# A change to a kernel

A Trainium2 kernel in raw Bass for eight cores. Each change is traced through the code before it is run; then its result is given, and at the end why.

## The inputs

From the reference program:

~~~python
kernel_name = 'mk_hybrid_d1_jaxref_r8_c9af60'
~~~

The reference program's inputs, by name, type and shape, before any split over the cores:

~~~text
L0_attn_a_hidden_states: float32 [8, 256, 128]
L0_attn_a_in_proj_w: float32 [512, 128]
L0_attn_a_conv_w: float32 [256, 1, 4]
L0_attn_a_conv_b: float32 [256]
L0_attn_a_A_log: float32 [4]
L0_attn_a_dt_w: float32 [4, 256]
L0_attn_a_dt_b: float32 [4]
L0_attn_a_B_w: float32 [256, 256]
L0_attn_a_C_w: float32 [256, 256]
L0_attn_a_D: float32 [4]
L0_attn_a_ln_w: float32 [256]
L0_attn_a_ln_b: float32 [256]
L0_attn_a_out_proj_w: float32 [128, 256]
L0_attn_b_W_DQ: float32 [64, 8]
L0_attn_b_W_UQ: float32 [8, 64]
L0_attn_b_W_DKV: float32 [128, 8]
L0_attn_b_W_UKV: float32 [16, 128]
L0_attn_b_W_QR: float32 [64, 8]
L0_attn_b_W_KR: float32 [64, 8]
L0_attn_b_W_O: float32 [8, 8]
L0_attn_b_q_norm_w: float32 [8]
L0_attn_b_k_norm_w: float32 [8]
L0_ffn_shared_w1: float32 [512, 128]
L0_ffn_shared_w2: float32 [128, 512]
L0_ffn_experts_w1: float32 [8, 512, 128]
L0_ffn_experts_w2: float32 [8, 128, 512]
L0_ffn_gate_w: float32 [8, 128]
~~~

## The kernel

This version passes the check below. Parts that the changes do not touch are left out, as marked.

~~~python
from contextlib import ExitStack
import numpy as np
import concourse.bass as bass
from concourse import mybir
F32 = mybir.dt.float32
F32R = mybir.dt.float32r
BF16 = mybir.dt.bfloat16
U32 = mybir.dt.uint32
I32 = mybir.dt.int32
ALU = mybir.AluOpType
ACT = mybir.ActivationFunctionType
AX = mybir.AxisListType
CORES = 8
P = 128
LN_EPS = 1e-5
RMS_EPS = 1.1920929e-07
MASKED = -1e30
def hybrid_kernel(nc, x, front_w, mamba_w, moe_w, latent_w, low_w, w_o_t, out):
    C, D = x.shape[1], x.shape[2]
    T = C * P
# ... lines 21 to 26 stand in the diff
    H = 16
    HD = D // H
    HG = 4
    NG = H // HG
    TILES = NG * C
    NSEC = 4
# ... lines 33 to 37 left out
    assert C == 2 and D == P and HALF == T and NE == 8
    with ExitStack() as ctx:
        def sb(name, shape, dt=F32, stack=ctx):
            return stack.enter_context(nc.sbuf_tensor(name, shape, dt))
        def sem(name):
            return ctx.enter_context(nc.semaphore(name))
        PS = ctx.enter_context(nc.psum_tensor("PS", [P, 8, 512], F32))
        X = sb("X", [P, C, D])
        ident = sb("ident", [P, 2 * P])
# ... lines 47 to 49 left out
        xn = sb("xn", [P, C, D])
# ... lines 51 to 62 left out
        latent_s = sb("latent_s", [P, 3 * HD])
        low_s = sb("low_s", [64, 4 * HD])
        w_o_s = sb("w_o_s", [HD, HD])
# ... lines 66 to 70 left out
        conv_w_s = field(front_s, KI * TAPS).rearrange("p (k t) -> p k t", k=KI)
        conv_b_s = field(front_s, KI)
        skip_s = field(front_s, KI)
        at[0] = 0
        dt_w_s = field(mamba_s, KI * NH).rearrange("p (k h) -> p k h", k=KI)
        bc_s = field(mamba_s, 2 * KI * DI)
        w_out_s = field(mamba_s, KI * D).rearrange("p (k n) -> p k n", k=KI)
        gate_w_s = field(mamba_s, NE)
        a_log_s, dt_b_s = (field(mamba_s, NH) for _ in range(2))
        ln_ws_s, ln_bs_s = (field(mamba_s, KI) for _ in range(2))
        qn_s, kn_s = (field(mamba_s, HD) for _ in range(2))
        small = sb("small", [HD, NSEC * HD])
        av = sb("av", [HD, HD])
        rep8 = sb("rep8", [HD, H, HD])
        wa_rep = sb("wa_rep", [P, NSEC * HD])
        w_all = sb("w_all", [P, NSEC, HG, HD])
# ... lines 87 to 105 left out
        mamba = ExitStack()
        raw = sb("raw", [P, 1 + NE, 2, HID], stack=mamba)
        xn_t = sb("xn_t", [P, TAPS - 1 + T], stack=mamba)
        w_tap = sb("w_tap", [P, TAPS, P], stack=mamba)
        conv_o = sb("conv_o", [P, T], stack=mamba)
        xs_t = sb("xs_t", [P, KI, T], stack=mamba)
# ... lines 112 to 122 stand in the diff
        dec = sb("dec", [P, NH, DEC], stack=mamba)
        mix = sb("mix", [P, NH, DEC], stack=mamba)
        yst = sb("yst", [P, C, 6], stack=mamba)
        ymv = sb("ymv", [P, C, 2], stack=mamba)
        ylg = sb("ylg", [P, C], stack=mamba)
        yrs = sb("yrs", [P, C], stack=mamba)
        gated = sb("gated", [P, C, DI], stack=mamba)
        g_t = sb("g_t", [P, C, DI], stack=mamba)
        mamba.close()
# ... lines 132 to 151 left out
        s_x = sem("s_x"); s_front = sem("s_front"); s_mw = sem("s_mw"); s_aw = sem("s_aw"); s_out = sem("s_out")
        s_raw = [sem(f"s_raw{k}") for k in range(1 + NE)]
        s_hi_a = sem("s_hi_a"); s_w_lo = sem("s_w_lo")
        s_const = sem("s_const"); s_ident = sem("s_ident"); s_rep = sem("s_rep"); s_head_in = sem("s_head_in")
        s_mv = sem("s_mv"); s_ln_lg = sem("s_ln_lg"); s_rs = sem("s_rs"); s_xn = sem("s_xn")
        s_stats = sem("s_stats"); s_x1 = sem("s_x1")
        s_zero = sem("s_zero"); s_xn_ps = sem("s_xn_ps"); s_xnt_a = sem("s_xnt_a"); s_xnt_d = sem("s_xnt_d")
        s_xc_ps = sem("s_xc_ps"); s_z_ps = sem("s_z_ps");
# ... lines 160 to 168 stand in the diff
        s_ob_ps = sem("s_ob_ps"); s_gated = sem("s_gated"); s_gt_ps = sem("s_gt_ps"); s_gt = sem("s_gt"); s_gt_d = sem("s_gt_d"); s_o_ps = sem("s_o_ps")
        s_ss = sem("s_ss"); s_sslg = sem("s_sslg"); s_rr = sem("s_rr")
        def pair(name):
            return [sem(f"{name}{m}") for m in range(2)]
        m_xt_ps = sem("m_xt_ps"); m_xh = pair("m_xh"); m_xl = sem("m_xl"); m_xt = pair("m_xt")
        m_lg_ps = sem("m_lg_ps"); m_lg = pair("m_lg"); m_gap = pair("m_gap"); m_th = pair("m_th")
        m_gates = pair("m_gates"); m_gates_ps = sem("m_gates_ps"); m_gates_t = pair("m_gates_t")
# ... lines 176 to 178 left out
        s_aw_ps = sem("s_aw_ps"); s_small = sem("s_small"); s_qrow = sem("s_qrow"); s_small2 = sem("s_small2")
        s_wrep = sem("s_wrep"); s_wall = sem("s_wall"); s_rowk = sem("s_rowk"); s_pads = sem("s_pads")
        s_xa_ps = sem("s_xa_ps"); s_xat = sem("s_xat"); s_qkvm_ps = sem("s_qkvm_ps"); s_sq = sem("s_sq"); s_kw = sem("s_kw")
        s_v = sem("s_v"); s_k2 = sem("s_k2"); s_q1 = sem("s_q1"); s_qhi = sem("s_qhi")
        s_qlo = sem("s_qlo"); s_khi = sem("s_khi"); s_klo = sem("s_klo"); s_kt_ps = sem("s_kt_ps"); s_qt_ps = sem("s_qt_ps")
        s_qt = sem("s_qt"); s_kz_a = sem("s_kz_a"); s_kz_d = sem("s_kz_d"); s_kt = sem("s_kt"); s_kz_p = sem("s_kz_p")
        s_seen = sem("s_seen"); s_m_ps = sem("s_m_ps"); s_max = sem("s_max")
        s_nm = sem("s_nm"); s_q2_ps = sem("s_q2_ps"); s_q2 = sem("s_q2"); s_e_ps = sem("s_e_ps"); s_exp = sem("s_exp")
        s_pv = sem("s_pv"); s_ot = sem("s_ot"); s_ot_d = sem("s_ot_d");
        s_ox = sem("s_ox"); s_or = sem("s_or"); s_div = sem("s_div")
        block = ctx.enter_context(nc.Block())
        EARLY = 4
        def rows(c):
            return slice(c * P, (c + 1) * P)
# ... lines 193 to 198 left out
        def chunks(n):
            return [slice(0, 2 * T)] if n < UNITS - 1 else [slice(0, T), slice(T, 2 * T)]
        def whole(n, cols):
            return PS[:, n % RING, cols] if n < UNITS - 1 else h_last[:, cols]
# ... lines 203 to 211 stand in the diff
        picked = picks[:, 32:32 + C * NE].rearrange("p (c e) -> p c e", c=C)
        ln_rs = [PS[:, 3 - c, 511:512] for c in range(C)]
        turned = PS[:, 6:6 + C, 0:P]
        def projected(bank, n):
            return PS[:, bank:bank + n, :].rearrange("p i (c n) -> p (i c) n", c=C)[:, :, 0:NSEC * HG * HD]
# ... lines 217 to 223 left out
        def wide(t, b, n):
            return part(t, b).rearrange("p t j e -> p (t j) e").unsqueeze(2).broadcast_to((P, TILES // 2 * HG, n, HD))
        @block.sync
        def _(sp):
            sp.dma_start(X[0:P // 2, :, :], x[0:P // 2]).then_inc(s_x, 16)
            sp.dma_start(front_s[0:P // 2, :], front_w[0:P // 2]).then_inc(s_front, 16)
            for dst, src in ((latent_s, latent_w), (low_s, low_w), (w_o_s, w_o_t)):
                sp.dma_start(dst[:, :], src).then_inc(s_aw, 16)
            sp.dma_start(mamba_s[:, :], mamba_w).then_inc(s_mw, 16)
            for k in range(1 + NE):
                sp.dma_start(raw[:, k, :, :], moe_w[k]).then_inc(s_raw[k], 16)
            for m in range(2):
# ... lines 236 to 238 left out
                for i, (e0, e1) in enumerate(((0, 2), (2, NE))):
                    sp.dma_start(gates_b[:, e0:e1, :].rearrange("p e t -> p (e t)"),
                                 gates_d[m][C * e0:C * e1, :].rearrange("(o j) p -> o (j p)", o=1)
                                 .broadcast_to((P, (e1 - e0) * T))).then_inc(m_gb[i][m], 16)
            sp.wait_ge(m_res[1], 1)
            sp.dma_start(out[:, 0, :], X[:, 0, :]).then_inc(s_out, 16)
            sp.wait_ge(s_out, 16 * C)
        @block.gpsimd
        def _(pool):
            def take_low(k, part):
                pool.wait_ge(s_hi_a, 2 * k + part + 1)
                pool.tensor_tensor(w_lo[:, k, part, :], raw[:, k, part, :], w_hi[:, k, part, :].bitcast(F32),
                                   ALU.subtract).then_inc(s_w_lo, 1)
            def constants():
                pool.memset(ident[:, :], 0.0).then_inc(s_const, 1)
                pool.wait_ge(s_const, 1)
                pool.affine_select(out=ident[:, 0:P], in_=ident[:, 0:P], compare_op=ALU.not_equal, fill=1.0,
# ... lines 256 to 258 left out
                pool.tensor_copy(rep8[:, :, :], ident[0:HD, 0:HD].unsqueeze(1).broadcast_to((HD, H, HD))).then_inc(s_rep, 1)
# ... lines 260 to 266 left out
                pool.tensor_tensor(head_in[:, :], head_of[:, 0:2 * HG], head_of[:, 2 * HG:H], ALU.add).then_inc(s_head_in, 1)
                pool.wait_ge(s_head_in, 1)
                pool.tensor_tensor(head_in[:, 0:HG], head_in[:, 0:HG], head_in[:, HG:2 * HG], ALU.add).then_inc(s_head_in, 1)
            def masks():
# ... lines 271 to 276 left out
                pool.affine_select(out=mask_st[:, :, :], in_=mask_st[:, :, :], compare_op=ALU.is_ge, fill=MASKED,
                                   base=0, pattern=[[0, 4], [1, P]], channel_multiplier=-1).then_inc(s_const, 1)
                pool.tensor_copy(ident_b[:, :], ident[:, 0:P]).then_inc(s_const, 1)
            def mamba_weights():
# ... lines 281 to 294 stand in the diff
                pool.tensor_tensor(w_all[:, :, :, :], wa_rep[:, :].rearrange("p (s e) -> p s e", s=NSEC).unsqueeze(2)
                                   .broadcast_to((P, NSEC, HG, HD)),
                                   head_in[:, 0:HG].unsqueeze(1).unsqueeze(3).broadcast_to((P, NSEC, HG, HD)),
                                   ALU.mult).then_inc(s_wall, 1)
# ... lines 299 to 313 left out
            def hide_future(g):
                pairs = [[0, HG], [1, P]]
                for c, at_ in enumerate((0, T)):
                    pool.wait_ge(s_exp, 2 * g + c + 1)
                    pool.affine_select(out=probs[:, g % 3, :, at_:at_ + P], in_=probs[:, g % 3, :, at_:at_ + P],
# ... lines 319 to 332 stand in the diff
            late_keys()
            pool.wait_ge(s_kz_p, HG)
            for g in range(NG - 1):
                hide_future(g)
        @block.scalar
        def _(act):
# ... lines 339 to 346 left out
            def round_high(k, part):
                act.wait_ge(s_raw[k], 16)
                act.copy(w_hi[:, k, part, :], raw[:, k, part, :]).then_inc(s_hi_a, 1)
            def mamba_act():
                act.dma_start(X[P // 2:P, :, :], x[P // 2:P]).then_inc(s_x, 16)
# ... lines 352 to 355 left out
                act.copy(xn_t[:, TAPS - 1:TAPS - 1 + P], PS[:, 0, 0:P]).then_inc(s_xnt_a, 1)
# ... lines 357 to 359 left out
                act.activation(xs_t[:, 0, :], PS[:, 2, 0:T], ACT.Silu, bias=conv_b_s[:, 0:1]).then_inc(s_xs, 1)
                act.wait_ge(s_tap, TAPS)
                act.activation(xs_t[:, 1, :], conv_o[:, :], ACT.Silu).then_inc(s_xs, 1)
# ... lines 363 to 365 left out
                act.wait_ge(s_nabs, 1)
                act.activation(u[:, :, :], nabs[:, :, :], ACT.Exp).then_inc(s_u, 1)
                act.wait_ge(s_u, 1)
                act.activation(lg[:, :, :], u[:, :, :], ACT.Ln, bias=1.0).then_inc(s_lg, 1)
                act.wait_ge(s_mw, 16)
                act.activation(ea[:, :], a_log_s, ACT.Exp).then_inc(s_ea, 1)
                act.wait_ge(s_la, 1)
# ... lines 373 to 382 stand in the diff
                    act.copy(c_t[:, k, :], PS[:, (1, 7)[k], 0:T]).then_inc(s_ct, 1)
                for k in range(1, EARLY):
                    for part in range(2):
                        round_high(k, part)
                def turned_gate(c):
                    act.wait_ge(s_zt_ps, c + 1)
                    act.copy(z_t[:, c, :], PS[:, 5 + c, 0:DI]).then_inc(s_zt, 1)
                turned_gate(0)
                act.wait_ge(s_gt_ps, 1)
                act.copy(g_t[:, 0, :], PS[:, 2, 0:DI]).then_inc(s_gt, 1)
                turned_gate(1)
                act.wait_ge(s_ymv, C)
# ... lines 395 to 407 stand in the diff
                    ln_root(3)
                    act.preload_act_table(ACT.Silu)
                def hidden(n):
                    act.wait_ge(m_up[m], n + 1)
                    if n >= RING:
                        act.wait_ge(m_lo[m], n - RING + 1)
                        act.wait_ge(m_down[m], n - RING + 1)
# ... lines 415 to 420 stand in the diff
                hidden(1)
                act.wait_ge(m_gap[m], 1)
                act.activation(th[:, :], gap[:, :], ACT.Tanh, scale=0.5).then_inc(m_th[m], 1)
# ... lines 424 to 427 left out
            def attn_act():
                both_logs()
                ln_root(2)
                for c in range(C):
                    act.wait_ge(s_xa_ps, c + 1)
                    act.copy(xa_t[:, rows(c)], turned[:, c, :]).then_inc(s_xat, 1)
# ... lines 434 to 443 left out
                def key_high(b):
                    act.wait_ge(s_k2, b + 1)
                    act.copy(slots(k_pad, b, 0, 2).bitcast(F32R), wide(k2, b, 2)).then_inc(s_khi, 1)
                def query_high(b):
                    act.wait_ge(s_q1, b + 1)
                    act.copy(slots(q_pad, b, 0, 3)[:, :, 0:3:2, :].bitcast(F32R), wide(q1, b, 2)).then_inc(s_qhi, 1)
                def value_columns(b):
                    act.wait_ge(s_k2, b + 1)
                    act.copy(part(v_pad, b)[:, :, :, 0:HD], section(b, 2)).then_inc(s_v, 1)
                def turned_keys(g):
                    act.wait_ge(s_kt_ps, 1)
                    for j in range(HG // 2):
                        lanes = slice(SLOT * j, SLOT * (j + 1))
                        act.copy(k_z[lanes, g, j, :], PS[lanes, 4, g * T:(g + 1) * T]).then_inc(s_kz_a, 1)
                def turned_queries(g):
                    act.wait_ge(s_qt_ps, 1)
                    act.copy(q_t[:, 0, g, :], PS[:, 7, g * T:(g + 1) * T]).then_inc(s_qt, 1)
                def queries_out(g):
                    act.wait_ge(s_q2_ps, g + 1)
                    act.copy(q_t[:, 1, g, :], PS[:, 3, 0:T]).then_inc(s_q2, 1)
                def values_out(g):
                    act.wait_ge(s_pv, g + 1)
                    act.copy(o_t[:, g, :], PS[:, o_bank(g), 0:T]).then_inc(s_ot, 1)
# ... lines 467 to 484 left out
                act.copy(k_t[:, :, :], PS[:, 5, :].rearrange("p (g t) -> p g t", g=2)).then_inc(s_kt, 1)
                act.wait_ge(s_qt_ps, 2)
                act.copy(q_t[:, 0, 2:NG, :], PS[:, 3, :].rearrange("p (g t) -> p g t", g=2)).then_inc(s_qt, 1)
                act.wait_ge(s_kt, 1)
                for j in range(HG):
                    lanes = slice(SLOT * j, SLOT * (j + 1))
                    act.copy(k_z[lanes, 2, j, :], k_t[lanes, 0, :]).then_inc(s_kz_a, 1)
# ... lines 492 to 511 left out
            act.dma_start(out[:, 1, :], X[:, 1, :]).then_inc(s_out, 16)
        @block.tensor
        def _(pe):
            eye = ident[:, 0:P]
            def keep_clock(n, bank):
                for _ in range(n):
                    pe.matmul(PS[:, bank, :], still[:, 0:P], still[:, :], start=True, stop=True)
            def mamba_pe():
                pe.wait_ge(s_ident, 1)
                for c in range(C):
                    pe.wait_ge(s_xn, c + 1)
                    pe.transpose(PS[:, c, 0:P], xn[:, c, :], eye).then_inc(s_xn_ps, 1)
                pe.wait_ge(s_front, 2 * 16)
                for t in range(TAPS):
                    mm = pe.transpose(tap_rows[:, t, :], conv_w_s[:, 0, t:t + 1].broadcast_to((P, P)), eye)
# ... lines 527 to 533 left out
                    mm = pe.matmul(PS[:, 2, 0:T], w_tap[:, t, :], xn_t[:, t:t + T], start=t == 0, stop=t == TAPS - 1)
                mm.then_inc(s_xc_ps, 1)
                for c in range(C):
                    first = TAPS - 1 + c * P
# ... lines 538 to 564 stand in the diff
                                     start=k == 0 and place == 0, stop=k == KI - 1 and (place == 1 or bank > 0))
                def turned_decays(half):
                    for h in (2 * half, 2 * half + 1):
                        for c in range(C):
                            at_ = (h % 2) * T + c * P
                            mm = pe.transpose(PS[:, 2 + half, at_:at_ + P], AB[:, c, h:h + 1].broadcast_to((P, P)), eye)
                    mm.then_inc(s_ab_ps, 1)
                project(0, 0, 0, 0, 0)
# ... lines 573 to 585 stand in the diff
                pe.wait_ge(s_bt, 1)
                lanes = [slice(HP * i, HP * (i + 1)) for i in range(2)]
                for k in range(KI):
                    pe.wait_ge(s_ct, k + 1)
# ... lines 590 to 594 left out
                pe.wait_ge(s_skip, KI)
                for c in range(C):
                    for k in range(KI):
                        pe.matmul(PS[:, c, k * P:(k + 1) * P], xs_t[:, k, rows(c)], skip_d[:, k, :], start=k == 0, stop=False)
                def y_first(h):
                    pe.wait_ge(s_mix, h + 1)
                    own = slice(h * HP, (h + 1) * HP)
                    return pe.matmul(PS[:, 0, own], mix[:, h, 0:P], xdt[:, 0, own], start=False, stop=h == NH - 1)
                def y_second(h):
                    own = slice(h * HP, (h + 1) * HP)
                    pe.matmul(PS[:, 1, own], mix[:, h, P:T], xdt[:, 0, own], start=False, stop=False)
                    return pe.matmul(PS[:, 1, own], mix[:, h, T:DEC], xdt[:, 1, own], start=False, stop=h == NH - 1)
# ... lines 607 to 614 left out
                def turned_gate(c):
                    for k in range(KI):
                        mm = pe.transpose(PS[:, 5 + c, k * P:(k + 1) * P], z_act[:, c, k * P:(k + 1) * P], eye)
                    mm.then_inc(s_zt_ps, 1)
# ... lines 619 to 625 stand in the diff
                    pe.wait_ge(s_gated, c + 1)
# ... lines 627 to 657 stand in the diff
                def up_weights(n, i):
                    e, h = n // 2, n % 2
                    return (w[:, e, 0, (2 * h + i) * P:(2 * h + i + 1) * P] for w in (w_hi, w_lo))
                def up_from_high(n, i):
# ... lines 662 to 694 left out
                    mm.then_inc(m_down[m], 1)
                def logits_of_rows():
                    pe.wait_ge(m_xt[m], 1)
                    for c in range(C):
# ... lines 699 to 704 stand in the diff
                up_from_high(1, 0)
                pe.wait_ge(m_xl, m + 1)
                up_from_low(0, 0)
                up_from_high(0, 1)
                up_from_low(0, 1).then_inc(m_up[m], 1)
                logits_of_rows()
# ... lines 711 to 716 stand in the diff
                        pe.wait_ge(m_lg[m], 1)
                        pe.wait_ge(m_gates[m], 1)
                        pe.transpose(PS[0:C * NE, 7, 0:P], gates[:, :, :].rearrange("p e c -> p (e c)"),
                                     eye).then_inc(m_gates_ps, 1)
# ... lines 721 to 724 left out
                for c in range(C):
                    pe.matmul(PS[:, 6 + c, 0:P], acc[:, rows(c)], eye, start=True, stop=False)
                for c in range(C):
                    pe.wait_ge(m_gated[m], NE + c + 1)
                    pe.matmul(PS[:, 6 + c, 0:P], gy[:, NE % 2, rows(c)], eye, start=False, stop=True).then_inc(m_acc_ps[m], 1)
            def attn_pe():
                keep_clock(9, 0)
                for c in range(C):
                    pe.wait_ge(s_xn, C * 2 + c + 1)
                    pe.transpose(turned[:, c, :], xn[:, c, :], eye).then_inc(s_xa_ps, 1)
                pe.wait_ge(s_wall, 1)
                for half in range(2):
                    for c in range(C):
                        pe.wait_ge(s_xat, c + 1)
                        for i in (2 * half, 2 * half + 1):
                            strip = slice(i * SLOT, (i + 1) * SLOT)
                            mm = pe.matmul(PS[:, i, c * 2 * P:c * 2 * P + NSEC * HG * HD], xa_t[strip, rows(c)],
                                           w_all[strip, :, :, :].rearrange("p s j e -> p (s j e)"), start=True, stop=True)
                    mm.then_inc(s_qkvm_ps, 1)
                keep_clock(11, 5)
                def turn_pad(pad, bank, at_, g):
                    for c in range(C):
                        mm = pe.transpose(PS[:, bank, at_ + c * P:at_ + (c + 1) * P],
                                          pad[:, C * g + c, :, :].rearrange("p j s -> p (j s)"), eye)
# ... lines 749 to 776 left out
                def second_maxima(g):
                    wide = m_banks(g)[0]
                    for b in range(2):
                        both = PS[:, wide + b, :].rearrange("p (j t) -> p j t", j=2)
                        for c in range(C):
                            mm = pe.matmul(both[:, :, rows(c)], q_t[:, 0, g, P:T], k_z[:, g, 2 * b:2 * b + 2, rows(c)],
# ... lines 783 to 831 left out
                def turn_keys(half):
                    pe.wait_ge(s_klo, half + 1)
                    turn_pad(k_pad, 4 + half, 0, 2 * half)
                    turn_pad(k_pad, 4 + half, T, 2 * half + 1).then_inc(s_kt_ps, 1)
                def turn_queries(half):
                    pe.wait_ge(s_qlo, half + 1)
                    turn_pad(q_pad, (7, 3)[half], 0, 2 * half)
                    turn_pad(q_pad, (7, 3)[half], T, 2 * half + 1).then_inc(s_qt_ps, 1)
# ... lines 840 to 844 left out
                keep_clock(3, 5)
# ... lines 846 to 874 left out
                for half in range(2):
                    for i in range(2):
                        g = 2 * half + i
# ... lines 878 to 881 left out
                        for c in range(C):
                            mm = pe.transpose(PS[:, 4 * half + c, i * P:(i + 1) * P], o_t[:, g, rows(c)], eye)
                    mm.then_inc(s_or, 1)
                keep_clock(12, 6)
# ... lines 886 to 890 left out
        def _(dve):
            def tile_stats(n, c):
                dve.bn_stats(ln_st[:, c, :], X[:, c, :]).then_inc(s_stats, 1)
                dve.wait_ge(s_stats, C * n + c + 1)
                dve.bn_aggr(ln_mv[:, c, :], ln_st[:, c, :]).then_inc(s_mv, 1)
            def normalise(n):
                for c in range(C):
                    dve.wait_ge(s_rs, C * n + c + 1)
                    dve.scalar_tensor_tensor(xn[:, c, :], X[:, c, :], ln_mv[:, c, 0:1], ln_rs[c].broadcast_to((P, D)),
                                             ALU.subtract, ALU.mult).then_inc(s_xn, 1)
            def convolution():
                dve.wait_ge(s_xc_ps, 1)
                dve.tensor_scalar(conv_o[:, :], PS[:, 3, 0:T], conv_w_s[:, 1, TAPS - 1:TAPS], conv_b_s[:, 1:2],
                                  ALU.mult, ALU.add).then_inc(s_tap, 1)
                for delay in range(1, TAPS):
                    dve.wait_ge(s_tap, delay)
                    dve.scalar_tensor_tensor(conv_o[:, delay:T], PS[:, 3, 0:T - delay],
                                             conv_w_s[:, 1, TAPS - 1 - delay:TAPS - delay], conv_o[:, delay:T],
# ... lines 909 to 935 stand in the diff
            def decays():
                def decay(h):
                    dve.wait_ge(s_ab_ps, h // 2 + 1)
                    a = PS[:, 2 + h // 2, (h % 2) * T:(h % 2 + 1) * T]
                    dve.tensor_tensor_scan(dec[:, h, 0:T], a, ident[:, :], 0.0, ALU.mult, ALU.add)
                    dve.tensor_tensor_scan(dec[:, h, T:DEC], a[:, P:T], ident[:, 0:P], 0.0, ALU.mult, ALU.add).then_inc(s_dec, 1)
                def weigh(h):
                    dve.wait_ge(s_dec, h + 1)
                    dve.wait_ge(s_g_ps, h + 1)
                    dve.tensor_tensor(mix[:, h, :], dec[:, h, :], PS[:, 4 + h, 0:DEC], ALU.mult).then_inc(s_mix, 1)
                for h in range(NH - 1):
                    decay(h)
                weigh(0)
                decay(NH - 1)
                for h in range(1, NH):
                    weigh(h)
            def gate_rows():
                for c in range(C):
# ... lines 954 to 958 left out
                    dve.scalar_tensor_tensor(gated[:, c, :], PS[:, c, 0:DI], ymv[:, c, 0:1], z_act[:, c, :],
                                             ALU.subtract, ALU.mult).then_inc(s_gated, 1)
                dve.wait_ge(s_gt_ps, C)
                dve.tensor_copy(g_t[:, 1, :], PS[:, 3, 0:DI]).then_inc(s_gt_d, 1)
            def mamba_dve():
# ... lines 964 to 971 left out
                def tap_weights(first):
                    own = slice(first, first + TAPS // 2)
                    dve.tensor_tensor(w_tap[:, own, :], w_in_s[:, 0:P].unsqueeze(1).broadcast_to((P, TAPS // 2, P)),
                                      tap_rows[:, own, :], ALU.mult).then_inc(s_w_tap, 1)
# ... lines 976 to 982 left out
                dve.wait_ge(s_mw, 16)
                dve.scalar_tensor_tensor(row_k[:, :, :], qn_s.unsqueeze(1).broadcast_to((P, HG, HD)), HD ** -0.5,
                                         kn_s.unsqueeze(1).broadcast_to((P, HG, HD)), ALU.mult, ALU.mult).then_inc(s_rowk, 1)
# ... lines 986 to 1002 stand in the diff
                    dve.wait_ge(m_xt_ps, C * m + c + 1)
                    dve.tensor_copy(XH[:, rows(c)], turned[:, c, :]).then_inc(m_xh[m], 1)
                dve.wait_ge(m_xh[m], C)
                dve.tensor_tensor(XL[:, :].rearrange("p (c t) -> p c t", c=C), turned,
                                  XH[:, :].rearrange("p (c t) -> p c t", c=C).bitcast(F32), ALU.subtract).then_inc(m_xl, 1)
                def low(n):
                    for i, cols in enumerate(chunks(n)):
                        dve.wait_ge(m_hi[m], n + 1 + i)
                        dve.tensor_tensor(h_lo[:, n % RING, cols], whole(n, cols), h_hi[:, n % RING, cols].bitcast(F32),
                                          ALU.subtract).then_inc(m_lo[m], 1)
                def best():
# ... lines 1014 to 1018 left out
                    dve.drain()
                    dve.tensor_copy(top_s, top[:, :, 0:2])
                    dve.drain()
                    dve.tensor_tensor(gap[:, :], top[:, :, 0], top_s[:, :, 1], ALU.subtract).then_inc(m_gap[m], 1)
                    for c in range(C):
                        dve.max_index(top_i[:, c, :], top[:, c, :], logits[:, c, :])
                def pick_experts():
                    dve.drain()
                    dve.tensor_copy(top_if, top_i[:, :, 0:2])
                    dve.wait_ge(s_const, 9)
                    dve.drain()
                    for i in range(2):
                        dve.tensor_tensor(pick[:, i, :, :], iota[:, :].unsqueeze(1).broadcast_to((P, C, NE)),
                                          top_if[:, :, i:i + 1].broadcast_to((P, C, NE)), ALU.is_equal)
                def gate_rows():
                    dve.wait_ge(m_th[m], 1)
                    for i in range(2):
                        dve.tensor_scalar(top_p[:, i, :], th[:, :], 0.5 - i, 0.5, ALU.mult, ALU.add)
                    dve.drain()
                    for i in range(2):
                        dve.tensor_tensor((pick[:, 0, :, :], picked)[i], pick[:, i, :, :],
                                          top_p[:, i, :].unsqueeze(2).broadcast_to((P, C, NE)), ALU.mult)
                    dve.drain()
                    dve.tensor_tensor(gates[:, :, :].rearrange("p e c -> p c e"), pick[:, 0, :, :], picked,
                                      ALU.add).then_inc(m_gates[m], 1)
                def gate(e):
                    dve.wait_ge(m_down[m], 2 * (e + 1))
                    o = PS[:, down_bank(e), 0:T]
                    if e == 0:
                        dve.tensor_copy(acc[:, :], o).then_inc(m_acc[m], 1)
                        dve.drain().then_inc(m_gated[m], 1)
# ... lines 1050 to 1054 left out
                    dve.tensor_tensor(gy[:, e % 2, :], gates_b[:, e - 1, :], o, ALU.mult).then_inc(m_gated[m], 1)
                def add(e):
                    dve.wait_ge(m_gated[m], e + 1)
                    dve.wait_ge(m_acc[m], e)
                    dve.tensor_tensor(acc[:, :], acc[:, :], gy[:, e % 2, :], ALU.add).then_inc(m_acc[m], 1)
                low(0)
                best()
                low(1)
                pick_experts()
                low(2)
                gate_rows()
                low(3)
# ... lines 1067 to 1069 left out
                for n in range(4, UNITS):
# ... lines 1071 to 1074 left out
                    low(n)
                    if n in expert_at:
                        add(expert_at[n])
                gate(NE - 1)
                add(NE - 1)
                dve.wait_ge(m_down[m], UNITS)
                for c in range(C):
                    dve.tensor_tensor(gy[:, NE % 2, rows(c)], gates_b[:, NE - 1, rows(c)], PS[:, down_bank(NE), rows(c)],
                                      ALU.mult).then_inc(m_gated[m], 1)
                for c in range(C):
                    dve.wait_ge(m_acc_ps[m], c + 1)
                    dve.tensor_tensor(X[:, c, :], X[:, c, :], PS[:, 6 + c, 0:P], ALU.add).then_inc(m_res[m], 1)
# ... lines 1087 to 1090 left out
            def attn_dve():
                normalise(2)
                dve.wait_ge(s_rowk, 1)
                def weigh_keys(b):
                    dve.wait_ge(s_sq, b + 1)
                    dve.tensor_tensor(part(kw, b), section(b, 1), row_k[:, :, :].unsqueeze(1).broadcast_to((P, 4, HG, HD)),
                                      ALU.mult).then_inc(s_kw, 1)
                def mean_squares(b):
                    dve.wait_ge(s_sq, b + 1)
                    dve.tensor_reduce(part(ss, b).rearrange("p t s j -> p (t s j)"),
                                      sq[:, 4 * b:4 * b + 4, :].rearrange("p t (n e) -> p (t n) e", e=HD),
                                      AX.X, ALU.add).then_inc(s_ss, 1)
                def roots(b, s):
                    return part(ss, b)[:, :, s, :].unsqueeze(3).broadcast_to((P, TILES // 2, HG, HD))
                def keys(b):
                    dve.wait_ge(s_kw, b + 1)
                    dve.wait_ge(s_rr, b + 1)
                    dve.tensor_tensor(part(k1, b), part(kw, b), roots(b, 1), ALU.mult)
                    dve.tensor_tensor(part(q1, b), section(b, 0), roots(b, 0), ALU.mult).then_inc(s_q1, 1)
                def rotated(b):
                    dve.drain()
                    dve.tensor_tensor(part(k2, b), part(k1, b), section(b, 3), ALU.add).then_inc(s_k2, 1)
                def key_low(b):
                    dve.wait_ge(s_khi, b + 1)
                    dve.tensor_tensor(slots(k_pad, b, 2, 1).bitcast(F32R), wide(k2, b, 1), slots(k_pad, b, 0, 1),
                                      ALU.subtract).then_inc(s_klo, 1)
                def query_low(b):
                    dve.wait_ge(s_qhi, b + 1)
                    dve.tensor_tensor(slots(q_pad, b, 1, 1).bitcast(F32R), wide(q1, b, 1), slots(q_pad, b, 0, 1),
                                      ALU.subtract).then_inc(s_qlo, 1)
# ... lines 1121 to 1140 left out
                for g in range(NG):
                    wide_, narrow = m_banks(g)
                    dve.wait_ge(s_m_ps, 2 * g + 1)
                    dve.tensor_reduce(neg_max[:, g, 0, :], PS[:, narrow, :].rearrange("p (j t) -> p j t", j=HG), AX.X, ALU.max,
                                      negate=True).then_inc(s_max, 1)
                    dve.wait_ge(s_m_ps, 2 * g + 2)
                    dve.tensor_reduce(neg_max[:, g, 1, :], PS[:, wide_:wide_ + 2, :].rearrange("p k (j t) -> p (k j) t", j=2),
                                      AX.X, ALU.max, negate=True).then_inc(s_max, 1)
# ... lines 1149 to 1152 left out
                    dve.tensor_tensor(nm_lo.bitcast(F32R), neg_max[:, g, :, :], nm_hi, ALU.subtract).then_inc(s_nm, 1)
# ... lines 1154 to 1157 left out
                def row_values(half):
                    return PS[:, 4 * half:4 * half + C, 0:2 * P].rearrange("p c (h e) -> p c h e", e=SLOT)
                def sums(half):
                    dve.wait_ge(s_or, half + 1)
                    dve.reciprocal(den[:, half], row_values(half)[:, :, :, HD]).then_inc(s_div, 1)
                def divided(half):
                    dve.wait_ge(s_div, 2 * half + 1)
                    dve.tensor_tensor(o_r[:, half], row_values(half)[:, :, :, 0:HD],
                                      den[:, half].unsqueeze(3).broadcast_to((P, C, H // 2, HD)), ALU.mult).then_inc(s_div, 1)
                def added(half):
                    dve.wait_ge(s_div, 2 * half + 2)
                    own = X[:, :, half * H // 2 * HD:(half + 1) * H // 2 * HD]
                    dve.tensor_tensor(own, own, o_r[:, half].rearrange("p c h e -> p c (h e)"), ALU.add).then_inc(s_ox, 1)
# ... lines 1171 to 1183 left out
def kernel(**inputs):
# ... lines 1185 to 1196 left out
    shared = dict(
        front_w=np.concatenate([a["in_proj_w"].T, on_partitions(a["conv_w"].reshape(-1, a["conv_w"].shape[-1])),
                                on_partitions(a["conv_b"].reshape(-1, 1)),
                                on_partitions(np.repeat(a["D"], a["in_proj_w"].shape[0] // 2 // len(a["D"])).reshape(-1, 1))], axis=1),
# ... lines 1201 to 1219 left out
~~~

## The check

Each version is built for the chip and then run in the instruction-level simulator with its race detector on. The run must end, and the outputs must be finite and agree with the reference within bounds. A version can fail by a data race, a semaphore race, a deadlock, NaN or inf, wrong values, a read of memory that it has not written, or a refusal by the build. The simulator fills memory that was never written with NaN and refuses most reads of bytes that still belong to an earlier tile. The race detector takes semaphore waits and drains, with what follows from them, as order. Queue order serves between TensorE's matmuls and transposes, except in the row-tile case below; on another engine it does not order a compute instruction's write after an earlier compute instruction's read, whatever the distance. It also counts as data races, when nothing orders them, two engines on one PSUM bank and 32-partition quadrant, reads included; two matmuls from different row tiles of one tiling mode into one bank and quadrant; and two Pool instructions in which different Q7 cores both read or both write the same 16 partitions, the cores being counted from each operand's start partition. A wait on an engine's compute instruction covers its earlier compute instructions. Most reads of SBUF or PSUM bytes last written under another tensor's name are refused, padding included.

## Change 1, to the kernel above

~~~diff
--- before.py
+++ after.py
@@ -21,6 +21,7 @@
     KI, NH, TAPS = 2, 4, 4
     DI = KI * P
     HP = DI // NH
+    HEAD = HP + NH
     NE = moe_w.shape[0] - 1
     HID = moe_w.shape[3]
     HALF = HID // 2
@@ -112,11 +113,12 @@
         z_act = sb("z_act", [P, C, DI], stack=mamba)
         xdt = sb("xdt", [P, C, DI], stack=mamba)
         ea = sb("ea", [P, NH], stack=mamba)
-        nabs, vp, u, lg, DT_s, la, AB = (sb(f"dt_{n}", [P, C, NH], stack=mamba)
-                                         for n in ("nabs", "vp", "u", "lg", "DT", "la", "AB"))
+        v_half, v, nabs, vp, q, u, lg, DT_s, la, AB = (sb(f"dt_{n}", [P, C, NH], stack=mamba)
+                                                       for n in ("half", "v", "nabs", "vp", "q", "u", "lg", "DT", "la", "AB"))
         b_t = sb("b_t", [P, KI, T], stack=mamba)
         c_t = sb("c_t", [P, KI, T], stack=mamba)
         skip_d = sb("skip_d", [P, KI, P], stack=mamba)
+        turn_w = sb("turn_w", [P, KI, 2 * HEAD], stack=mamba)
         wo_w = sb("wo_w", [P, KI, D], stack=mamba)
         wo_b = sb("wo_b", [P, KI, D], stack=mamba)
         z_t = sb("z_t", [P, C, DI], stack=mamba)
@@ -160,9 +162,9 @@
         s_tap_row = sem("s_tap_row"); s_w_tap = sem("s_w_tap"); s_tap = sem("s_tap")
         s_z = sem("s_z"); s_zt_ps = sem("s_zt_ps"); s_zt = sem("s_zt"); s_wo = sem("s_wo");
         s_skip = sem("s_skip"); s_v_ps = sem("s_v_ps")
-        s_xs = sem("s_xs"); s_ea = sem("s_ea")
+        s_turn_w = sem("s_turn_w"); s_xs = sem("s_xs"); s_ea = sem("s_ea")
         s_nabs = sem("s_nabs"); s_u = sem("s_u"); s_lg = sem("s_lg")
-        s_la = sem("s_la"); s_ab = sem("s_ab"); s_b_ps = sem("s_b_ps"); s_c_ps = sem("s_c_ps"); s_xr_ps = sem("s_xr_ps")
+        s_la = sem("s_la"); s_ab = sem("s_ab"); s_b_ps = sem("s_b_ps"); s_c_ps = sem("s_c_ps")
         s_bt = sem("s_bt"); s_ct = sem("s_ct"); s_xdt = sem("s_xdt")
         s_ab_ps = sem("s_ab_ps"); s_dec = sem("s_dec"); s_g_ps = sem("s_g_ps"); s_mix = sem("s_mix")
         s_y_ps = sem("s_y_ps"); s_yst = sem("s_yst"); s_ymv = sem("s_ymv"); s_ylg = sem("s_ylg"); s_yrs = sem("s_yrs")
@@ -203,9 +205,10 @@
         DOWN_BANKS = (4, 6, 7, 5)
         def down_bank(e):
             return DOWN_BANKS[e % len(DOWN_BANKS)]
-        x_rows = PS[:, 5:5 + C, 0:KI * P]
-        v, w, e_w, r_w, DT, v_raw = (PS[:, 3, T + C * NH * i:T + C * NH * (i + 1)].rearrange("p (c h) -> p c h", c=C)
-                                     for i in range(6))
+        x_and_steps = PS[:, 5:5 + C, 0:NH * HEAD]
+        x_rows = x_and_steps.rearrange("p c (h e) -> p c h e", h=NH)[:, :, :, 0:HP]
+        v_parts = [x_and_steps[:, :, 2 * HEAD * (k + 1) - NH:2 * HEAD * (k + 1)] for k in range(KI)]
+        w, n_r, DT = (PS[:, 3, T + C * NH * i:T + C * NH * (i + 1)].rearrange("p (c h) -> p c h", c=C) for i in range(3))
         tap_rows = PS[:, 4, :].rearrange("p (t n) -> p t n", t=TAPS)
         picks = PS[:, 5, 384:512]
         top_s, top_if, top_p = (picks[:, 4 * i:4 * (i + 1)].rearrange("p (a b) -> p a b", a=2) for i in range(3))
@@ -281,14 +284,18 @@
                 pool.wait_ge(s_front, 2 * 16)
                 for k in range(KI):
                     pool.tensor_scalar(skip_d[:, k, :], ident[:, 0:P], skip_s[:, k:k + 1], None, ALU.mult).then_inc(s_skip, 1)
+            def turning_weights():
+                pool.memset(turn_w[:, :, :], 0.0).then_inc(s_turn_w, 1)
+                pool.wait_ge(s_turn_w, 1)
+                for k in range(KI):
+                    pool.tensor_copy(turn_w[:, k, :].rearrange("p (h e) -> p h e", h=2)[:, :, 0:HP],
+                                     ident[:, 0:P].rearrange("p (h e) -> p h e", h=2)).then_inc(s_turn_w, 1)
             def output_weights():
                 pool.wait_ge(s_mw, 16)
+                pool.tensor_copy(turn_w[:, :, 2 * HEAD - NH:2 * HEAD], dt_w_s).then_inc(s_turn_w, 1)
                 for t, by in ((wo_b, ln_bs_s), (wo_w, ln_ws_s)):
                     for k in range(KI):
                         pool.tensor_scalar(t[:, k, :], w_out_s[:, k, :], by[:, k:k + 1], None, ALU.mult).then_inc(s_wo, 1)
-            def query_row():
-                pool.wait_ge(s_small, 3)
-                pool.tensor_tensor(small[:, 3 * HD:4 * HD], small[:, 3 * HD:4 * HD], qn_s[0:HD, :], ALU.mult).then_inc(s_qrow, 1)
             def attention_weights():
                 pool.wait_ge(s_wrep, 1)
                 pool.wait_ge(s_head_in, 2)
@@ -319,14 +326,13 @@
                                        compare_op=ALU.is_ge, fill=0.0, base=0, pattern=pairs,
                                        channel_multiplier=-1).then_inc(s_seen, 1)
             constants()
+            turning_weights()
             mamba_weights()
             masks()
             output_weights()
             for k in range(1 + NE):
                 for part in range(2):
                     take_low(k, part)
-                if k == 1:
-                    query_row()
                 if k == NE - 1:
                     attention_weights()
             attention_pads()
@@ -373,10 +379,6 @@
                 act.activation(AB[:, :, :], la[:, :, :], ACT.Exp, scale=-1.0).then_inc(s_ab, 1)
                 act.wait_ge(s_b_ps, 1)
                 act.copy(b_t[:, :, :], PS[:, 0, :].rearrange("p (q t) -> p q t", q=KI)).then_inc(s_bt, 1)
-                act.wait_ge(s_aw_ps, 1)
-                act.copy(av[:, :], PS[0:HD, 7, 4 * HD:5 * HD]).then_inc(s_small, 1)
-                act.mul(small[:, 3 * HD:4 * HD], PS[0:HD, 7, 3 * HD:4 * HD], HD ** -0.5).then_inc(s_small, 1)
-                act.copy(small[:, 0:2 * HD], PS[0:HD, 7, 0:2 * HD]).then_inc(s_small, 1)
                 for k in range(KI):
                     round_high(0, k)
                     act.wait_ge(s_c_ps, k + 1)
@@ -395,13 +397,14 @@
                 act.activation(ylg[:, :], ymv[:, :, 1], ACT.Ln, bias=LN_EPS).then_inc(s_ylg, 1)
                 act.wait_ge(s_ylg, 1)
                 act.activation(yrs[:, :], ylg[:, :], ACT.Exp, scale=-0.5).then_inc(s_yrs, 1)
-                act.wait_ge(s_aw_ps, 2)
-                act.copy(small[:, 2 * HD:3 * HD], PS[0:HD, 7, 5 * HD:6 * HD]).then_inc(s_small2, 1)
                 for part in range(2):
                     round_high(EARLY, part)
-                act.wait_ge(s_aw_ps, 3)
-                act.copy(wa_rep[:, :], PS[:, 7, 0:NSEC * HD]).then_inc(s_wrep, 1)
+                act.wait_ge(s_aw_ps, 1)
+                act.copy(av[:, :], PS[0:HD, 3, 4 * HD:5 * HD]).then_inc(s_small, 1)
+                act.copy(small[:, 0:2 * HD], PS[0:HD, 3, 0:2 * HD]).then_inc(s_small, 1)
                 ln_root(1)
+                act.wait_ge(s_aw_ps, 2)
+                act.copy(small[:, 2 * HD:3 * HD], PS[0:HD, 2, 0:HD]).then_inc(s_small2, 1)
                 act.preload_act_table(ACT.Silu)
             def moe_act(m):
                 if m == 1:
@@ -415,6 +418,9 @@
                     for cols in chunks(n):
                         act.activation(h_hi[:, n % RING, cols], PS[:, n % RING, cols], ACT.Silu)
                         act.activation(whole(n, cols), PS[:, n % RING, cols], ACT.Silu).then_inc(m_hi[m], 1)
+                if m == 0:
+                    act.wait_ge(s_aw_ps, 3)
+                    act.copy(wa_rep[:, :], PS[:, 2, 0:NSEC * HD]).then_inc(s_wrep, 1)
                 act.wait_ge(m_xl, m + 1)
                 act.copy(xt[:, :].rearrange("p (c t) -> p c t", c=C), turned).then_inc(m_xt[m], 1)
                 hidden(0)
@@ -538,27 +544,14 @@
                     mm = pe.matmul(PS[:, 4, c * DI:(c + 1) * DI], xn_t[:, first:first + P], w_in_s[:, DI:2 * DI],
                                    start=True, stop=True)
                 mm.then_inc(s_z_ps, 1)
-                def rows_of_x(k):
+                pe.wait_ge(s_mw, 16)
+                pe.wait_ge(s_turn_w, 2 + KI)
+                for k in range(KI):
+                    pe.wait_ge(s_xs, k + 1)
                     for c in range(C):
-                        mm = pe.transpose(x_rows[:, c, k * P:(k + 1) * P], xs_t[:, k, rows(c)], eye)
-                    return mm
-                def attention_products():
-                    pe.wait_ge(s_aw, 16 * 3)
-                    low = [low_s[:, i * HD:(i + 1) * HD] for i in range(4)]
-                    dkv, uk, uv = (latent_s[:, i * HD:(i + 1) * HD] for i in range(3))
-                    for i, a, b in ((0, low[0], low[1]), (1, dkv, uk), (3, low[3], low[2]), (4, uv, dkv)):
-                        mm = pe.matmul(PS[0:HD, 7, i * HD:(i + 1) * HD], a, b, start=True, stop=True)
-                    mm.then_inc(s_aw_ps, 1)
-                attention_products()
-                pe.wait_ge(s_mw, 16)
-                pe.wait_ge(s_xs, 2)
-                for c in range(C):
-                    for k in range(KI):
-                        mm = pe.matmul(v_raw[:, c, :], xs_t[:, k, rows(c)], dt_w_s[:, k, :], start=c == 0 and k == 0,
-                                       stop=c == C - 1 and k == KI - 1)
+                        mm = pe.matmul(x_and_steps[:, c, 2 * HEAD * k:2 * HEAD * (k + 1)], xs_t[:, k, rows(c)], turn_w[:, k, :],
+                                       start=True, stop=True)
                 mm.then_inc(s_v_ps, 1)
-                rows_of_x(0)
-                rows_of_x(1).then_inc(s_xr_ps, 1)
                 def project(bank, weights, n, place, k):
                     first = (weights * KI + k) * DI + n * P
                     return pe.matmul(PS[:, bank, place * T:(place + 1) * T], bc_s[:, first:first + P], xs_t[:, k, :],
@@ -573,13 +566,12 @@
                 project(0, 0, 0, 0, 1)
                 project(0, 0, 1, 1, 0)
                 project(0, 0, 1, 1, 1).then_inc(s_b_ps, 1)
+                project(1, 1, 0, 0, 0)
                 pe.wait_ge(s_ab, 1)
                 turned_decays(0)
-                project(1, 1, 0, 0, 0)
                 project(1, 1, 0, 0, 1).then_inc(s_c_ps, 1)
                 pe.wait_ge(s_xdt, 1)
                 turned_decays(1)
-                pe.wait_ge(s_small, 3)
                 project(7, 1, 1, 0, 0)
                 project(7, 1, 1, 0, 1).then_inc(s_c_ps, 1)
                 pe.wait_ge(s_z, 1)
@@ -619,7 +611,7 @@
                 def norm_biases(c):
                     pe.wait_ge(s_zt, c + 1)
                     for k in range(KI):
-                        mm = pe.matmul(PS[:, 4, c * D:(c + 1) * D], z_t[:, c, k * P:(k + 1) * P], wo_b[:, k, :],
+                        mm = pe.matmul(PS[:, (4, 7)[c], c * D:(c + 1) * D], z_t[:, c, k * P:(k + 1) * P], wo_b[:, k, :],
                                        start=k == 0, stop=k == KI - 1)
                     mm.then_inc(s_ob_ps, 1)
                 def turned_rows(c):
@@ -627,31 +619,41 @@
                     for k in range(KI):
                         mm = pe.transpose(PS[:, 2 + c, k * P:(k + 1) * P], gated[:, c, k * P:(k + 1) * P], eye)
                     mm.then_inc(s_gt_ps, 1)
+                def output(c):
+                    pe.wait_ge((s_gt, s_gt_d)[c], 1)
+                    for k in range(KI):
+                        mm = pe.matmul(PS[:, 5 + c, 0:D], g_t[:, c, k * P:(k + 1) * P], wo_w[:, k, :],
+                                       start=k == 0, stop=k == KI - 1)
+                    mm.then_inc(s_o_ps, 1)
+                def attention_products():
+                    pe.wait_ge(s_aw, 16 * 3)
+                    low = [low_s[:, i * HD:(i + 1) * HD] for i in range(4)]
+                    dkv, uk, uv = (latent_s[:, i * HD:(i + 1) * HD] for i in range(3))
+                    for i, a, b in ((0, low[0], low[1]), (1, dkv, uk), (3, low[3], low[2]), (4, uv, dkv)):
+                        mm = pe.matmul(PS[0:HD, 3, i * HD:(i + 1) * HD], a, b, start=True, stop=True)
+                    mm.then_inc(s_aw_ps, 1)
                 turned_gate(0)
                 turned_rows(0)
                 turned_gate(1)
                 pe.wait_ge(s_wo, KI)
                 norm_biases(0)
-                pe.matmul(PS[0:HD, 7, 5 * HD:6 * HD], av[:, :], w_o_s[:, :], start=True, stop=True).then_inc(s_aw_ps, 1)
+                pe.wait_ge(s_wo, 2 * KI)
                 turned_rows(1)
+                output(0)
                 norm_biases(1)
-                pe.wait_ge(s_wo, 2 * KI)
-                for c in range(C):
-                    pe.wait_ge((s_gt, s_gt_d)[c], 1)
-                    for k in range(KI):
-                        mm = pe.matmul(PS[:, 5 + c, 0:D], g_t[:, c, k * P:(k + 1) * P], wo_w[:, k, :],
-                                       start=k == 0, stop=k == KI - 1)
-                    mm.then_inc(s_o_ps, 1)
+                output(1)
+                attention_products()
+                pe.wait_ge(s_small, 1)
+                pe.matmul(PS[0:HD, 2, 0:HD], av[:, :], w_o_s[:, :], start=True, stop=True).then_inc(s_aw_ps, 1)
+                keep_clock(2, 1)
+            def repeated_weights():
                 pe.wait_ge(s_small2, 1)
                 pe.wait_ge(s_qrow, 1)
                 pe.wait_ge(s_rep, 1)
-                pe.matmul(PS[:, 7, 0:NSEC * HD], rep8[:, :, :].rearrange("e h f -> e (h f)"), small[:, :],
+                pe.matmul(PS[:, 2, 0:NSEC * HD], rep8[:, :, :].rearrange("e h f -> e (h f)"), small[:, :],
                           start=True, stop=True).then_inc(s_aw_ps, 1)
-                keep_clock(6, 1)
             def moe_pe(m):
                 def turn_rows():
-                    if m == 0:
-                        pe.wait_ge(s_wrep, 1)
                     for c in range(C):
                         pe.wait_ge(s_xn, C * (1 + 2 * m) + c + 1)
                         pe.transpose(turned[:, c, :], xn[:, c, :], eye).then_inc(m_xt_ps, 1)
@@ -699,6 +701,8 @@
                         mm = pe.matmul(PS[:, 7, c * NE:(c + 1) * NE], xt[:, rows(c)], gate_w_s, start=True, stop=True)
                     mm.then_inc(m_lg_ps, 1)
                 turn_rows()
+                if m == 0:
+                    repeated_weights()
                 pe.wait_ge(m_xh[m], C)
                 pe.wait_ge(s_w_lo, 1)
                 up_from_high(0, 0)
@@ -711,6 +715,8 @@
                 up_from_low(1, 0)
                 up_from_high(1, 1)
                 up_from_low(1, 1).then_inc(m_up[m], 1)
+                if m == 0:
+                    pe.wait_ge(s_wrep, 1)
                 up(2)
                 for n in range(UNITS):
                     if n == 3:
@@ -909,27 +915,27 @@
                                              ALU.mult, ALU.add).then_inc(s_tap, 1)
             def step_sizes():
                 dve.wait_ge(s_v_ps, 1)
-                dve.tensor_tensor(v, v_raw, dt_b_s.unsqueeze(1).broadcast_to((P, C, NH)), ALU.add)
+                dve.tensor_tensor(v_half[:, :, :], v_parts[0], dt_b_s.unsqueeze(1).broadcast_to((P, C, NH)), ALU.add)
                 dve.drain()
-                dve.tensor_scalar(vp[:, :, :], v, 0.0, None, ALU.max)
+                dve.tensor_tensor(v[:, :, :], v_half[:, :, :], v_parts[1], ALU.add)
                 dve.drain()
-                dve.scalar_tensor_tensor(nabs[:, :, :], vp[:, :, :], -2.0, v, ALU.mult, ALU.add).then_inc(s_nabs, 1)
+                dve.scalar_tensor_tensor(nabs[:, :, :], v[:, :, :], -1.0, v[:, :, :], ALU.mult, ALU.min).then_inc(s_nabs, 1)
+                dve.tensor_scalar(vp[:, :, :], v[:, :, :], 0.0, None, ALU.max)
+                dve.drain()
                 dve.wait_ge(s_u, 1)
                 dve.tensor_scalar(w, u[:, :, :], 1.0, None, ALU.add)
+                dve.tensor_tensor(q[:, :, :], vp[:, :, :], u[:, :, :], ALU.add)
                 dve.drain()
-                dve.scalar_tensor_tensor(e_w, w, -1.0, u[:, :, :], ALU.add, ALU.subtract)
-                dve.drain()
-                dve.tensor_tensor(r_w, vp[:, :, :], e_w, ALU.subtract)
+                dve.scalar_tensor_tensor(n_r, w, -1.0, q[:, :, :], ALU.add, ALU.subtract)
                 dve.wait_ge(s_lg, 1)
                 dve.drain()
-                dve.tensor_tensor(DT, lg[:, :, :], r_w, ALU.add)
+                dve.tensor_tensor(DT, lg[:, :, :], n_r, ALU.subtract)
                 dve.wait_ge(s_ea, 1)
                 dve.drain()
                 dve.tensor_tensor(la[:, :, :], DT, ea[:, :].unsqueeze(1).broadcast_to((P, C, NH)), ALU.mult).then_inc(s_la, 1)
                 dve.tensor_copy(DT_s[:, :, :], DT)
                 dve.drain()
-                dve.wait_ge(s_xr_ps, 1)
-                dve.tensor_tensor(heads(xdt[:, :, :]), heads(x_rows),
+                dve.tensor_tensor(heads(xdt[:, :, :]), x_rows,
                                   DT_s[:, :, :].unsqueeze(3).broadcast_to((P, C, NH, HP)), ALU.mult).then_inc(s_xdt, 1)
             def heads(t):
                 return t.rearrange("p c (h e) -> p c h e", h=NH)
@@ -986,17 +992,19 @@
                 step_sizes()
                 decays()
                 gate_rows()
-                dve.wait_ge(s_ob_ps, C)
-                dve.tensor_tensor(X[:, :, :], X[:, :, :], PS[:, 4, 0:C * D].rearrange("p (c n) -> p c n", c=C),
-                                  ALU.add).then_inc(s_x1, 1)
                 dve.wait_ge(s_yrs, 1)
-                dve.wait_ge(s_x1, 1)
-                for c in range(C):
+                for c in range(C):
+                    dve.wait_ge(s_ob_ps, c + 1)
+                    dve.tensor_tensor(X[:, c, :], X[:, c, :], PS[:, (4, 7)[c], c * D:(c + 1) * D], ALU.add).then_inc(s_x1, 1)
                     dve.wait_ge(s_o_ps, c + 1)
+                    dve.wait_ge(s_x1, 2 * c + 1)
                     dve.scalar_tensor_tensor(X[:, c, :], PS[:, 5 + c, 0:D], yrs[:, c:c + 1], X[:, c, :],
                                              ALU.mult, ALU.add).then_inc(s_x1, 1)
-                    dve.wait_ge(s_x1, c + 2)
+                    dve.wait_ge(s_x1, 2 * c + 2)
                     tile_stats(1, c)
+                dve.wait_ge(s_small, 2)
+                dve.scalar_tensor_tensor(small[:, 3 * HD:4 * HD], PS[0:HD, 3, 3 * HD:4 * HD], HD ** -0.5, qn_s[0:HD, :],
+                                         ALU.mult, ALU.mult).then_inc(s_qrow, 1)
             def moe_dve(m):
                 normalise(1 + 2 * m)
                 for c in range(C):
~~~

### Trace

1. The diff, hunk by hunk.
- `HEAD = HP + NH`: 64 + 4 = 68.
- SBUF: new `v_half`, `v`, `q` (32 B each per partition) and `turn_w` [P, 2, 136] (1088 B).
- Semaphores: `s_turn_w` in, `s_xr_ps` out.
- PSUM views: `x_and_steps` over banks 5 and 6, `v_parts`, and `w, n_r, DT` in bank 3.
- Pool: `turning_weights` and the `dt_w_s` copy in, `query_row` out.
- ACT: the `av`, `small` and `wa_rep` evacuations move later and read banks 3 and 2 instead of 7.
- PE: x transposes and step products become one matmul per (k, c). `project` is reordered. `norm_biases` uses banks 4 and 7. `output(c)` is interleaved. `attention_products` moves to the end, in bank 3. The `av` product goes to bank 2. `repeated_weights` moves into `moe_pe(0)`, in bank 2.
- DVE: new step-size arithmetic, a per-tile X update, and the query row from bank 3.

2. `turn_w`. Who writes all 136 columns before PE reads? `pool.memset` covers everything (count 1) and is waited on. The copies put identity columns 0:64 and 64:128 into 0:64 and 68:132 for k = 0 and 1 (counts 2 and 3). The copy of `dt_w_s` [P, 2, 4] goes to 132:136 after `s_mw` (count 4). PE waits for `2 + KI` = 4, which is the total, so no partial set can meet it. The Pool copies write columns disjoint from each other, and the memset they overwrite was waited on. This closes.

3. The merged product. For k = 0 columns 0:136 are written, for k = 1 columns 136:272, in bank 5 + c. The 272 fp32 values take 1088 B, inside one bank. The second `start=True` clears bits and keeps data, as the Trainium skill's PSUM page says, and both groups are already complete. `x_rows` takes e = 0:64 of each 68. `v_parts[0]` is 132:136 and `v_parts[1]` is 268:272. The shapes match `heads(xdt)`. The removed `s_xr_ps` wait is covered, since `s_v_ps` now rises on the last of these matmuls.

4. Step sizes. Does the algebra hold? `nabs` = min(-v, v) = -|v|. `q` = vp + u. `n_r` = (w - 1) - vp - u. `DT` = lg - n_r = lg + vp + u - (w - 1), equal to the old form. Each tensor operation has at most one PSUM input: `v_parts[0]` with `dt_b_s`, `v_half` with `v_parts[1]`, `w` with `q`, `lg` with `n_r`. Drains stand between each producer and its reader, and one stands after `vp` before `q` uses it. This closes on `dve.drain()`.

5. PE reordering. `project(1, 1, 0, 0, 0)` now precedes `s_ab`. It writes bank 1 and `turned_decays(0)` writes bank 2, so the open group in bank 1 keeps its bits. `turned_decays(1)` overwrites bank 3 only after `s_xdt`, by which time `DT` has been copied into `DT_s`. Dropping the `s_small` wait before bank 7 goes with the products leaving bank 7.

6. Output stage. `norm_biases(1)` writes bank 7, last read by `weigh(3)`. `turned_rows(1)` has waited `s_gated` ≥ 2, which DVE raises after `weigh(3)`. `output(0)` writes bank 5 after `norm_biases(0)` waited `s_zt` ≥ 1, and `output(1)` writes bank 6 after `s_zt` ≥ 2. The `s_x1` counts per tile are 1, 2, then 3, 4, matching waits `2 * c + 1` and `2 * c + 2`. DVE works on bank 4 or 5 while PE works on 7 or 6. This closes.

7. Deadlock around the attention weights? PE raises `s_aw_ps` to 1 after `output(1)`. ACT copies `av` (`s_small` 1) and `small` (2). PE does the `av` product (`s_aw_ps` 2), and ACT copies it (`s_small2`). DVE raises `s_qrow`. PE later raises `s_aw_ps` to 3 and ACT raises `s_wrep`. No printed wait points backwards.

8. Banks 2 and 3 in that sequence. Who else uses them? `ln_rs = [PS[:, 3 - c, 511:512] for c in range(C)]` places the layer-norm roots in bank 3 (c = 0) and bank 2 (c = 1), all partitions. `normalise` reads `ln_rs[c]` after `s_rs`. The body of `ln_root` is left out, but it is the ACT routine between the printed `s_mv` producers and the `s_rs` consumers. The `normalise` reads are printed in any case.

9. First test, bank 3. ACT order: `act.copy(av...)`, `act.copy(small[:, 0:2 * HD]...)` (`s_small` = 2), then `ln_root(1)`. DVE order: `tile_stats(1, 1)`, then `dve.wait_ge(s_small, 2)` and the read `PS[0:HD, 3, 3 * HD:4 * HD]`. Is that read ordered against the root written to bank 3? Statistics finish before the read is issued, so they cannot cover it. `s_small` = 2 precedes `ln_root(1)`, so it holds nothing back. `s_qrow` is awaited only by PE, in `repeated_weights`. With the root written by ACT, DVE and ACT meet in bank 3, quadrant 0, unordered.

10. Second test, bank 2. PE waits `s_small` ≥ 1 and writes `PS[0:HD, 2, 0:HD]`, raising `s_aw_ps` to 2. ACT waits for that value only after `ln_root(1)`. The statistics that feed the root wait for `s_o_ps`, raised by `output(1)`, which precedes `attention_products`. So nothing orders the PE write with the root written to `PS[:, 2, 511:512]`.

11. Third test, resting on printed lines only. After `ln_root(1)`, ACT does `act.copy(small[:, 2 * HD:3 * HD], PS[0:HD, 2, 0:HD])`. DVE goes on to `normalise(1)`, which for c = 1 waits `s_rs` ≥ 4 and reads `ln_rs[1]` in bank 2. The ACT copy comes later than its `s_rs` increments, and DVE has no wait on `s_small2`. The columns differ (0:8 against 511), but the Trainium skill's PSUM page says two engines on one bank and quadrant collide whatever the address, reads against reads included. This is an unordered pair.

12. Remaining places. `repeated_weights` writes bank 2 after `turn_rows` waited for both `s_xn` increments, so the root reads are over by then. ACT copies bank 2 to `wa_rep` after `s_aw_ps` 3, and PE waits `s_wrep` before `up(2)`. That part closes. The total SBUF space cannot be formed, and growth is about 1.2 KiB.

13. Weighing. The arithmetic, counts and shapes hold. The move from bank 7 to banks 3 and 2 puts the attention products beside the layer-norm roots with no wait between engines. The pairs in steps 9 to 11 lack an order on every schedule, so a race detector should report a PSUM bank conflict before any value is compared. The forecast is a data race.

Verdict before the run: it fails with a data race (chance of passing: 6 in 100).

### Result

The version failed with a data race.

~~~text
PsumBankConflict: PSUM bank conflict (core 0): DVE READ(PS) and the earlier Activation WRITE(PS) both use PSUM bank 3, partitions 0-31, and nothing orders them: the earlier instruction is Activation instruction #36 and engine DVE is only synchronized with Activation instructions through #34.
Prior Instruction I-263 : ACT Activation wait:S[s_ln_lg]>=3 out=[dt.float32@PS_set+2047:[[4096, 128], [1, 1]]] in=[dt.float32@ln_lg_set:[[2, 128], [1, 1]], 0, -0.5, 0] func=ActivationFunctionType.Exp  update:S[s_rs]++1
Current Instruction I-1634 : DVE TensorScalarPtr wait:S[s_small]>=2 out=[dt.float32@small_set+24:[[32, 8], [1, 8]]] in=[dt.float32@PS_set+1560:[[4096, 8], [1, 8]], 0.3535533905932738, dt.float32@mamba_s_set+1308:[[1324, 8], [1, 8]]] op0=AluOpType.mult reverse0=False op1=AluOpType.mult reverse1=False apply_transpose=False is_tensor_scalar_addr=False is_scalar_tensor_tensor=True is_tensor_tensor_scan=False negate_second_output=False  update:S[s_qrow]++1
~~~

## Trying a fix

Step 9 found it. Activation's root goes to offset 2047, column 511 of bank 3; DVE reads that bank from 1560 after `s_small` 2, hence instruction #34, not #36. The read needs `s_rs` 3; the bank 2 product and copy of steps 10 and 11 must precede `ln_root(1)`.

~~~diff
--- before.py
+++ after.py
@@ -403,7 +403,7 @@
                 act.copy(av[:, :], PS[0:HD, 3, 4 * HD:5 * HD]).then_inc(s_small, 1)
                 act.copy(small[:, 0:2 * HD], PS[0:HD, 3, 0:2 * HD]).then_inc(s_small, 1)
-                ln_root(1)
                 act.wait_ge(s_aw_ps, 2)
                 act.copy(small[:, 2 * HD:3 * HD], PS[0:HD, 2, 0:HD]).then_inc(s_small2, 1)
+                ln_root(1)
                 act.preload_act_table(ACT.Silu)
             def moe_act(m):
@@ -1004,4 +1004,5 @@
                     tile_stats(1, c)
                 dve.wait_ge(s_small, 2)
+                dve.wait_ge(s_rs, C + 1)
                 dve.scalar_tensor_tensor(small[:, 3 * HD:4 * HD], PS[0:HD, 3, 3 * HD:4 * HD], HD ** -0.5, qn_s[0:HD, :],
                                          ALU.mult, ALU.mult).then_inc(s_qrow, 1)
~~~

`s_rs` 3 puts the query-row read after the bank 3 root. PE's product and Activation's copy in bank 2 now precede both roots, and `s_rs` 4 orders `normalise(1)` after them. No cycle appears: the product needs only `s_small` 1, and the statistics behind the roots are issued before the new DVE wait. A fault hidden in later printed reordering or left-out lines remains the main risk, and a modest one. Chance of passing: 87 in 100.

The patched version passed the check.

The run confirms that the two edits together clear the check; neither was tested alone, and the patched version was not run on a chip. The patch cures the fault with real waits. It gives up overlap: the roots wait for the `av` product and its copy, and the query row waits for a root. "must precede `ln_root(1)`" is too strong for bank 2: PE could instead wait for `s_rs` 4 before the `av` product, and DVE for `s_small2` 1 before `normalise(1)`. In bank 3 the query row could also follow `normalise(1)`, whose own waits on `s_rs` would order it after the root. That both roots are Activation's rests partly on the left-out `ln_root`.

## Why change 1 failed

The deciding rule is the check's, stated in the Trainium skill's PSUM page as well: two engines on one bank and quadrant need an order, whatever the columns. Earlier, bank 7 kept the products clear of the roots. The page measures such overlaps on trn2 as `PSUM_COLLISION` with wrong reads, so on a chip the query-row read can return wrong data when the accesses coincide.

The trace in hindsight. The forecast of a data race was right. Step 9 decided it and named the reported pair.

One premise there is not ensured by the code: "Statistics finish before the read is issued". `tile_stats` waits `s_stats`, which covers `bn_stats`; in the failing version nothing awaits the final `bn_aggr` before the read. The conclusion stands, because the root need not wait for the read.

Steps 8 and 9 rested on the left-out body of `ln_root`; I-263 settles that ACT writes the root in bank 3. Step 11 claims to rest "on printed lines only", which is not so: that ACT raises `s_rs` inside `ln_root` is not printed, and I-263 shows it for tile 0.

Steps 10 and 11 name further pairs in bank 2: PE's `av` product with the root, and ACT's copy with `normalise(1)`, whose wait for c = 1 is indeed `s_rs` ≥ 4. The message reports neither. The patched version keeps these accesses in bank 2 and places the product and the copy before `ln_root(1)`, so it passed with both pairs ordered; no run left them unordered with the bank 3 pair mended.

To carry over. When scratch products move to another PSUM bank, list every small resident of that bank, such as a one-column root, and require a semaphore order, one way or the other, between each pair of accesses by different engines to the same 32-partition quadrant of that bank, even where the columns are disjoint.
